# A change to a kernel

A Trainium2 kernel in Tile for eight cores. Each change is traced through the code before it is run; then its result is given, and at the end why.

## The inputs

From the reference program:

~~~python
kernel_name = 'mk_macaron_d1_jaxref_r4_a2a419'
~~~

The reference program's inputs, by name, type and shape, before any split over the cores:

~~~text
L0_attn_x: bfloat16 [4, 2048, 256]
L0_attn_Wq: bfloat16 [256, 256]
L0_attn_bq: bfloat16 [256]
L0_attn_Wk: bfloat16 [256, 256]
L0_attn_bk: bfloat16 [256]
L0_attn_Wv: bfloat16 [256, 256]
L0_attn_bv: bfloat16 [256]
L0_attn_Wo: bfloat16 [256, 256]
L0_attn_bo: bfloat16 [256]
L0_ffn_router_w: bfloat16 [256, 8]
L0_ffn_w1: bfloat16 [256, 1024]
L0_ffn_b1: bfloat16 [1024]
L0_ffn_w2: bfloat16 [1024, 256]
L0_ffn_b2: bfloat16 [256]
~~~

## The kernel

This version passes the check below.

~~~python
import numpy as np
import ml_dtypes
import concourse.bass as bass
import concourse.tile as tile
from concourse import mybir
from concourse.libnrt import PhysicalAddress, logical_to_physical_core_id
from concourse.kernels.custom_comms.operand import get_peer_info
ACT = mybir.ActivationFunctionType
ALU = mybir.AluOpType
AX = mybir.AxisListType
F32 = mybir.dt.float32
BF = mybir.dt.bfloat16
ET = mybir.EngineType
P = 128
D = 256
NH = 16
NT = 8
CT = 4
CW = CT * P
NF = 8
SCALE = 0.25
EPS = 1e-5
GC0 = 0.7978845608028654
GC1 = 0.044715
HOLD = 1.001
PE_COLS = 1800
SHIFT = 20.0
TINY = 1e-36
SUM_MIN = 1e-30
SUM_MAX = 1e33
def input_shard_spec():
    return {"L0_attn_x": (("core_a", "core_b"), "hbm", None)}
def _constants():
    half = 8
    inv = 1.0 / 10000.0 ** (np.arange(half, dtype=np.float32) / half)
    ang = np.outer(np.arange(2048, dtype=np.float32), inv)
    ang = np.concatenate([ang, ang], axis=-1)
    cs = np.concatenate([np.cos(ang), np.sin(ang)], axis=-1).astype(np.float32)
    table = np.zeros((8, 4, 32, 1024), np.float32)
    for r in range(8):
        own = cs[(r % 2) * 1024 : (r % 2 + 1) * 1024]
        own = own.reshape(P, NT, 32).transpose(2, 1, 0).reshape(32, 1024)
        table[r] = own
    ident = np.eye(P, dtype=np.float32).astype(ml_dtypes.bfloat16)
    fold = np.zeros((P, P), np.float32)
    for p in range(P):
        for m in range(P):
            if p // 32 == m // 32 and p % 16 == m % 16:
                fold[p, m] = 1.0
    fold = fold.astype(ml_dtypes.bfloat16)
    sel = np.zeros((P, 68), np.float32)
    for j in range(4):
        for d in range(16):
            sel[32 * j + d, 16 * j + d] = 1.0
        sel[32 * j + 16, 64 + j] = 1.0
    return table.reshape(1024, 1024), np.concatenate([ident, fold, sel.astype(ml_dtypes.bfloat16)], axis=1)
def _route(arm, dst_rank):
    rank = arm.logical % 8
    base = arm.logical - rank
    phys = logical_to_physical_core_id(base + dst_rank, arm.pa.node_id)
    info = get_peer_info(arm.pa, PhysicalAddress.from_phys(phys, node_id=arm.pa.node_id))
    return info.peer_pid, info.peer_routing_id, info.peer_dma_mask
def kernel(tc, ins, outs):
    nc = tc.nc
    table_np, mats_np = _constants()
    d_table = nc.inline_tensor(table_np, name="rope_table")
    d_mats = nc.inline_tensor(mats_np, name="mats_bf")
    pid = nc.sync.partition_id()
    x_in = ins["L0_attn_x"][0].rearrange("(p n) d -> p n d", n=NT)
    out_view = outs[0].rearrange("b (h p n) d -> (b h) p n d", h=2, n=NT)
    import contextlib
    with contextlib.ExitStack() as es:
        cp = es.enter_context(tc.sbuf_pool(name="const", bufs=1))
        wp = es.enter_context(tc.sbuf_pool(name="work", bufs=2))
        ptp = es.enter_context(tc.sbuf_pool(name="pt", bufs=6))
        ps_s = es.enter_context(tc.psum_pool(name="ps_s", bufs=3))
        ps_a = es.enter_context(tc.psum_pool(name="ps_a", bufs=1))
        ps_m = es.enter_context(tc.psum_pool(name="ps_m", bufs=1))
        def ctile(shape, dt, name):
            return cp.tile(shape, dt, name=name, tag=name)
        def pmisc(shape, dt, name):
            return ps_m.tile(shape, dt, name=name, tag="misc")
        def pacc(shape, dt, name):
            return ps_a.tile(shape, dt, name=name, tag="acc")
        def pbig(shape, dt, name):
            return ps_s.tile(shape, dt, name=name, tag="s")
        xp = [ctile([P, CT, D], BF, f"x{c}") for c in range(2)]
        wraw = {k: ctile([P, 2, D], BF, f"raw{k}") for k in ("Wk", "Wq", "Wv", "Wo")}
        mats = ctile([P, 2 * P + 68], BF, "mats")
        ident, fold, sel = mats[:, 0:P], mats[:, P : 2 * P], mats[:, 2 * P :]
        w1 = ctile([P, 2, 1024], BF, "w1")
        w2 = ctile([P, NF, D], BF, "w2")
        b1r = ctile([NF, P], BF, "b1r")
        blk = ctile([NF, NF, P], BF, "blk")
        rw = ctile([P, 2, 8], BF, "rw")
        rope = ctile([P, 1024], F32, "rope")
        rows = ctile([1, 5, D], BF, "rows")
        def wview(k):
            return ins[k].rearrange("(c p) f -> p c f", p=P)
        nc.sync.dma_start(out=xp[0][:, 0:2, :], in_=x_in[:, 0:2, :])
        nc.scalar.dma_start(out=xp[0][:, 2:4, :], in_=x_in[:, 2:4, :])
        nc.sync.dma_start(out=mats[:], in_=d_mats[:, :])
        nc.scalar.dma_start(out=wraw["Wk"][:], in_=wview("L0_attn_Wk"))
        nc.sync.dma_start(out=wraw["Wq"][:], in_=wview("L0_attn_Wq"))
        nc.scalar.dma_start(out=w1[:], in_=wview("L0_ffn_w1"))
        nc.sync.dma_start(out=b1r[:], in_=ins["L0_ffn_b1"][:].rearrange("(t p) -> t p", p=P))
        nc.sync.dma_start(out=rw[:], in_=wview("L0_ffn_router_w"))
        nc.sync.dma_start(out=wraw["Wv"][:], in_=wview("L0_attn_Wv"))
        nc.sync.dma_start(out=wraw["Wo"][:], in_=wview("L0_attn_Wo"))
        nc.sync.dma_start(out=xp[1][:], in_=x_in[:, CT:, :])
        nc.sync.dma_start(out=w2[:], in_=wview("L0_ffn_w2"))
        nc.sync.dma_start(out=rope[:], in_=d_table[bass.ds(pid * P, P), :])
        for i, k in enumerate(["L0_ffn_b2", "L0_attn_bq", "L0_attn_bk", "L0_attn_bv", "L0_attn_bo"]):
            nc.gpsimd.dma_start(out=rows[0:1, i, :], in_=ins[k][:].unsqueeze(0))
        warm = ctile([P, CW], BF, "warm")
        nc.vector.memset(warm[:], 0.0)
        ones = ctile([1, CW], BF, "ones")
        nc.vector.memset(ones[:], 1.0)
        nhalf = ctile([P, CT], F32, "nhalf")
        nc.gpsimd.memset(nhalf[:], -0.5)
        va = [ctile([P, CT, NH, 32], BF, f"va{c}") for c in range(4)]
        kT = [ctile([P, 4, CW], BF, f"kT{c}") for c in range(4)]
        qT = [ctile([P, 4, CW], BF, f"qT{c}") for c in range(2)]
        b1 = ctile([P, NF], F32, "b1")
        wT = {}
        bqk = {k: ctile([P, 4], F32, f"P{k}") for k in ("bq", "bk")}
        bvb = ctile([P, D], F32, "bvb")
        x1 = [ctile([P, CT, D], F32, f"x1_{c}") for c in range(2)]
        x2 = ctile([P, NT, D], F32, "x2")
        part = [ctile([P, CW], F32, f"part{g}") for g in range(4)]
        recs = ctile([P, 4, NT, 4], F32, "recs")
        lim = ctile([P, 4], F32, "lim")
        onec = ctile([P, 1], F32, "onec")
        nc.gpsimd.memset(onec[:], 1.0)
        okc = ctile([1, 1], F32, "okc")
        oks = ctile([1, 8, 1], F32, "oks")
        bad = ctile([1, 1], mybir.dt.int32, "bad")
        euler = ctile([P, 1, 8], F32, "euler")
        nc.gpsimd.memset(euler[:], float(np.e))
        def ln_pair_stats(src, a, b, mv, st, tag, stats=True):
            r = wp.tile([P, 2], F32, name=f"rs{tag}{a}", tag="rs", bufs=6)
            for t in range(a, b) if stats else ():
                nc.vector.bn_stats(st[:, t, :], src[:, t, :])
            for t in range(a, b):
                nc.vector.bn_aggr(mv[:, t, :], st[:, t, :])
            (nc.vector if b - a == 1 else nc.gpsimd).tensor_scalar(r[:, : b - a], mv[:, a:b, 1], EPS, None, op0=ALU.add)
            nc.gpsimd.tensor_tensor(r[:, : b - a], r[:, : b - a], nhalf[:, : b - a], op=ALU.pow)
            return r
        def ln_pair_norm(src, dst, a, b, mv, r):
            for t in range(a, b):
                nc.vector.tensor_scalar(dst[:, t, :], src[:, t, :], mv[:, t, 0:1], r[:, t - a : t - a + 1],
                                  op0=ALU.subtract, op1=ALU.mult)
        def safe_sums():
            flat = recs[:].rearrange("p g t j -> p (g t j)")
            nc.vector.tensor_reduce(lim[:, 0:1], flat, axis=AX.X, op=ALU.min)
            nc.vector.tensor_reduce(lim[:, 1:2], flat, axis=AX.X, op=ALU.max)
            nc.vector.tensor_scalar(lim[:, 2:3], lim[:, 0:1], 1.0 / SUM_MAX, None, op0=ALU.is_ge)
            nc.vector.scalar_tensor_tensor(lim[:, 3:4], lim[:, 1:2], 1.0 / SUM_MIN, lim[:, 2:3],
                                           op0=ALU.is_le, op1=ALU.mult)
        def ln_gen(src, dst, n, tag, before=None, between=None):
            st = wp.tile([P, CT, 6], F32, name=f"st{tag}", tag="st")
            mv = wp.tile([P, CT, 2], F32, name=f"mv{tag}", tag="mv")
            rs = []
            for a in range(0, n, 2):
                b = min(a + 2, n)
                if before is not None:
                    for t in range(a, b):
                        before(t)
                rs.append(ln_pair_stats(src, a, b, mv, st, tag))
                yield 99
            if between is not None:
                between()
            for i, a in enumerate(range(0, n, 2)):
                ln_pair_norm(src, dst, a, min(a + 2, n), mv, rs[i])
                yield 99
        def layernorm(*args, **kw):
            run(ln_gen(*args, **kw))
        work = [0]
        def mm(out, lhsT, rhs, **kw):
            work[0] += rhs.free_size() * rhs.partition_size() // P
            nc.tensor.matmul(out, lhsT=lhsT, rhs=rhs, **kw)
        def tr(out, src, idn):
            work[0] += P
            nc.tensor.transpose(out, src, idn)
        def transpose_gen(src, n, tag, out, pool=None, copy=None):
            w = n * P
            dst = wp.tile([P, 2, w], BF, name=f"tT{tag}", tag=f"tT{n}")
            ps = (pool or pmisc)([P, 2, w], BF, f"tp{tag}")
            for t in range(n):
                if t == 2:
                    yield HOLD
                for c in range(2):
                    tr(ps[:, c, t * P : (t + 1) * P], src[:, t, c * P : (c + 1) * P], ident)
            (copy or nc.vector.tensor_copy)(dst[:], ps[:])
            out.append(dst)
            yield 99
        def transposed(*args, **kw):
            out = []
            run(transpose_gen(*args, out, **kw))
            return out[0]
        def router_mm(xnT, n, tag, lp):
            for t in range(n):
                for c in range(2):
                    mm(lp[:, t, :], lhsT=xnT[:, c, t * P : (t + 1) * P], rhs=rw[:, c, :],
                       start=(c == 0), stop=(c == 1))
            top = wp.tile([P, CT, 8], F32, name=f"rt{tag}", tag="rt")
            d = wp.tile([P, CT, 2], F32, name=f"rd{tag}", tag="rd")
            for t in range(n):
                nc.vector.max(top[:, t, :], lp[:, t, :])
            nc.vector.tensor_tensor(d[:, :n], top[:, :n, 0:2], top[:, :n, 0:1].to_broadcast([P, n, 2]), op=ALU.subtract)
            nc.gpsimd.tensor_tensor(d[:, :n], euler[:, :, 0:2].to_broadcast([P, n, 2]), d[:, :n], op=ALU.pow)
            return d
        def router_w(d, n, tag):
            z = wp.tile([P, CT, 1], F32, name=f"rz{tag}", tag="rz")
            w = wp.tile([P, CT, 1], F32, name=f"rw{tag}", tag="rwt", bufs=4)
            nc.vector.tensor_tensor(z[:, :n], d[:, :n, 0:1], d[:, :n, 1:2], op=ALU.add)
            nc.vector.reciprocal(z[:, :n], z[:, :n])
            nc.vector.scalar_tensor_tensor(d[:, :n], d[:, :n], 0.5, z[:, :n].to_broadcast([P, n, 2]),
                                           op0=ALU.mult, op1=ALU.mult)
            nc.vector.tensor_tensor(w[:, :n], d[:, :n, 0:1], d[:, :n, 1:2], op=ALU.add)
            return w
        def router_last(xnT, lp):
            top = wp.tile([P, 8], F32, name="toplast", tag="toplast", bufs=1)
            d = wp.tile([P, 4], F32, name="dlast", tag="dlast", bufs=1)
            for c in range(2):
                mm(lp[:, 0, :], lhsT=xnT[:, c, :], rhs=rw[:, c, :], start=(c == 0), stop=(c == 1))
            nc.vector.max(top[:], lp[:, 0, :])
            nc.vector.tensor_scalar(d[:, 0:2], top[:, 0:2], top[:, 0:1], None, op0=ALU.subtract)
            nc.gpsimd.tensor_tensor(d[:, 0:2], euler[:, 0, 0:2], d[:, 0:2], op=ALU.pow)
            return d
        def router_last_w(d):
            nc.vector.tensor_scalar(d[:, 2:3], d[:, 0:1], d[:, 1:2], 2.0, op0=ALU.add, op1=ALU.mult)
            nc.vector.reciprocal(d[:, 2:3], d[:, 2:3])
            nc.vector.tensor_scalar(d[:, 3:4], d[:, 1:2], d[:, 2:3], None, op0=ALU.mult)
            w = wp.tile([P, CT, 1], F32, name="wlast", tag="rwt", bufs=4)
            nc.vector.scalar_tensor_tensor(w[:, 0, :], d[:, 0:1], d[:, 2:3], d[:, 3:4], op0=ALU.mult, op1=ALU.add)
            return w
        def ffn2_mm(ps, hT, t):
            mm(ps, lhsT=ones[:, :P], rhs=rows[0:1, 0, :], start=True, stop=False)
            for f in range(NF):
                mm(ps, lhsT=hT[:, f, t * P : (t + 1) * P], rhs=w2[:, f, :], start=False, stop=(f == NF - 1))
                if f % 2 == 1 and f < NF - 1:
                    yield HOLD
        def run(gen):
            for _ in gen:
                pass
        def hidden_direct(xnT, tag, after):
            hT = wp.tile([P, NF, CW], BF, name=f"hT{tag}", tag="hT4", bufs=2)
            for f in range(NF):
                ps = pbig([P, CW], F32, f"hp{tag}{f}")
                for c in range(2):
                    nc.tensor.matmul(ps[:], lhsT=w1[:, c, f * P : (f + 1) * P], rhs=xnT[:, c, :],
                                     start=(c == 0), stop=(c == 1))
                nc.scalar.activation(hT[:, f, :], ps[:], ACT.Gelu_apprx_tanh, bias=b1[:, f : f + 1])
                after(f)
            return hT
        def hidden_last(xnT, tag):
            hT = wp.tile([P, NF, P], BF, name=f"hT{tag}", tag="hT1", bufs=1)
            for a in range(2):
                ps = hidden_bias[a]
                for f in range(4):
                    for c in range(2):
                        mm(ps[:, f, :], lhsT=w1[:, c, (4 * a + f) * P : (4 * a + f + 1) * P], rhs=xnT[:, c, :],
                           start=False, stop=(c == 1 and f == 3))
                nc.scalar.activation(hT[:, 4 * a : 4 * a + 4, :], ps[:], ACT.Gelu_apprx_tanh)
            return hT
        hidden_bias = []
        tail_ps = []
        def prep_hidden_bias():
            for a in range(2):
                ps = pbig([P, 4, P], F32, f"hplast{a}")
                mm(ps[:], lhsT=b1r[:], rhs=blk[:, 4 * a : 4 * a + 4, :], start=True, stop=False)
                hidden_bias.append(ps)
        def hidden_tanh(xnT, n, tag, out):
            w = n * P
            hT = wp.tile([P, NF, w], BF, name=f"hT{tag}", tag=f"hT{n}", bufs=2 if n == 4 else 1)
            k = 512 // w
            s = 2 * k
            npair = NF // s
            if npair == 1:
                for f0 in (0, k):
                    ps = pmisc([P, k, w], F32, f"hp{tag}{f0}")
                    for b in range(k):
                        if b == k // 2:
                            yield HOLD
                        for c in range(2):
                            mm(ps[:, b, :], lhsT=w1[:, c, (f0 + b) * P : (f0 + b + 1) * P], rhs=xnT[:, c, :],
                               start=(c == 0), stop=(c == 1))
                    nc.vector.tensor_tensor(hT[:, f0 : f0 + k, :], ps[:],
                                            b1[:, f0 : f0 + k].unsqueeze(2).to_broadcast([P, k, w]), op=ALU.add)
                    yield 199
                v = wp.tile([P, s, w], BF, name=f"gv{tag}", tag="gv")
                nc.vector.tensor_tensor(v[:], hT[:], hT[:], op=ALU.mult)
                nc.vector.tensor_scalar(v[:], v[:], GC1, 1.0, op0=ALU.mult, op1=ALU.add)
                nc.vector.tensor_tensor(v[:], v[:], hT[:], op=ALU.mult)
                yield 199
                th = wp.tile([P, s, w], BF, name=f"gt{tag}", tag="gt")
                nc.scalar.activation(th[:], v[:], ACT.Tanh, scale=GC0)
                work[0] -= PE_COLS // 2
                yield 199
                nc.vector.tensor_scalar(th[:], th[:], 1.0, 0.5, op0=ALU.add, op1=ALU.mult)
                nc.vector.tensor_tensor(hT[:], th[:], hT[:], op=ALU.mult)
                yield 99
                out.append(hT)
                return
            for p in range(npair + 1):
                cur = hT[:, p * s : (p + 1) * s, :] if p < npair else None
                old = hT[:, (p - 1) * s : p * s, :] if p > 0 else None
                for a in range(2):
                    if cur is not None:
                        f0 = p * s + a * k
                        ps = pmisc([P, k, w], F32, f"hp{tag}{f0}")
                        mms = [(b, c) for b in range(k) for c in range(2)]
                        for i, (b, c) in enumerate(mms):
                            if i == len(mms) // 2:
                                yield HOLD
                            mm(ps[:, b, :], lhsT=w1[:, c, (f0 + b) * P : (f0 + b + 1) * P], rhs=xnT[:, c, :],
                                             start=(c == 0), stop=(c == 1))
                        nc.vector.tensor_tensor(hT[:, f0 : f0 + k, :], ps[:],
                                                b1[:, f0 : f0 + k].unsqueeze(2).to_broadcast([P, k, w]), op=ALU.add)
                    else:
                        yield 99
                    if old is not None and a == 0:
                        nc.vector.tensor_scalar(v[:], v[:], GC1, 1.0, op0=ALU.mult, op1=ALU.add)
                        nc.vector.tensor_tensor(v[:], v[:], old, op=ALU.mult)
                    if old is not None and a == 1:
                        th = wp.tile([P, s, w], BF, name=f"gt{tag}{p}", tag="gt")
                        nc.scalar.activation(th[:], v[:], ACT.Tanh, scale=GC0)
                        work[0] -= PE_COLS // 2
                    if cur is not None and a == 1:
                        v = wp.tile([P, s, w], BF, name=f"gv{tag}{p}", tag="gv")
                        nc.gpsimd.tensor_tensor(v[:], cur, cur, op=ALU.mult)
                    yield 199
                if old is not None:
                    nc.vector.tensor_scalar(th[:], th[:], 1.0, 0.5, op0=ALU.add, op1=ALU.mult)
                    nc.vector.tensor_tensor(old, th[:], old, op=ALU.mult)
                yield 99
            out.append(hT)
        def prep_weight(ps, k):
            for i in range(2):
                for o in range(2):
                    tr(ps[:, i, o * P : (o + 1) * P], wraw[k][:, o, i * P : (i + 1) * P], ident)
        def prep_qk(k):
            ps = pbig([P, 2, D], BF, f"wps{k}")
            prep_weight(ps, k)
            t = ctile([P, 2, NH, 32], BF, f"T{k}")
            v = ps[:].rearrange("p c (h d) -> p c h d", d=16)
            nc.scalar.copy(t[:, :, :, 0:16], v)
            nc.scalar.activation(t[:, :, :, 16:24], v[:, :, :, 8:16], ACT.Copy, scale=-1.0)
            nc.scalar.copy(t[:, :, :, 24:32], v[:, :, :, 0:8])
            wT[k] = t
        def prep_vo():
            ps = pbig([P, 2, 2, D], BF, "wpsvo")
            t = ctile([P, 2, 2, D], BF, "Tvo")
            for i, k in enumerate(("Wv", "Wo")):
                prep_weight(ps[:, i], k)
                wT[k] = t[:, i]
            nc.vector.tensor_copy(t[:], ps[:])
        def prep_bias_rows():
            for i, k in ((1, "bq"), (2, "bk")):
                t = ctile([1, NH, 32], BF, f"T{k}")
                v = rows[0:1, i, :].rearrange("p (h d) -> p h d", d=16)
                nc.gpsimd.tensor_copy(t[:, :, 0:16], v)
                nc.gpsimd.tensor_scalar(t[:, :, 16:24], v[:, :, 8:16], -1.0, None, op0=ALU.mult)
                nc.gpsimd.tensor_copy(t[:, :, 24:32], v[:, :, 0:8])
                wT[k] = t
        def prep_bias():
            ps = pacc([P, 8 + D], F32, "bps")
            for i, k in ((0, "bq"), (1, "bk")):
                for g in range(4):
                    mm(ps[:, 4 * i + g : 4 * i + g + 1], lhsT=wT[k][0:1, 4 * g : 4 * g + 4, :],
                                     rhs=ones[0:1, 0:1], start=True, stop=True)
            mm(ps[:, 8:], lhsT=ones[0:1, :P], rhs=rows[0:1, 3, :], start=True, stop=True)
            def evacuate():
                nc.vector.tensor_copy(bqk["bq"][:], ps[:, 0:4])
                nc.vector.tensor_copy(bqk["bk"][:], ps[:, 4:8])
                nc.vector.tensor_copy(bvb[:], ps[:, 8:])
            return evacuate
        def proj_mm(w, g, xnT, ps):
            for i in range(2):
                mm(ps[:], lhsT=wT[w][:, i, 4 * g : 4 * g + 4, :], rhs=xnT[:, i, :],
                                 start=(i == 0), stop=(i == 1))
                if i == 0:
                    yield HOLD
        def k_group(c, g, xnT, pool):
            ps = pool([P, CW], F32, f"pk{c}{g}")
            yield from proj_mm("Wk", g, xnT, ps)
            nc.vector.scalar_tensor_tensor(kT[c][:, g, :], ps[:], bqk["bk"][:, g : g + 1],
                                           rope[:, c * CW : (c + 1) * CW], op0=ALU.add, op1=ALU.mult)
            yield 199
        def q_group_a(c, g, xnT, pool, out):
            ps = pool([P, CW], F32, f"pq{c}{g}")
            yield from proj_mm("Wq", g, xnT, ps)
            r = wp.tile([P, CW], BF, name=f"rp{c}{g}", tag="rp")
            nc.vector.scalar_tensor_tensor(r[:], ps[:], bqk["bq"][:, g : g + 1],
                                           rope[:, c * CW : (c + 1) * CW], op0=ALU.add, op1=ALU.mult)
            out.append(r)
        def q_group_b(c, g, r, pool, copy):
            ps = pool([P, CW], F32, f"pf{c}{g}")
            mm(ps[:], lhsT=fold, rhs=r[:], start=True, stop=True)
            copy(qT[c][:, g, :], ps[:])
        def q_group(c, g, xnT, pool):
            out = []
            yield from q_group_a(c, g, xnT, pool, out)
            yield 199
            q_group_b(c, g, out[0], pool, nc.vector.tensor_copy)
            yield 199
        def v_proj(c, xnT, pools):
            for t0, pool in ((0, pools[0]), (2, pools[1])):
                ps = pool([P, 2, D], F32, f"pv{c}{t0}")
                for b in range(2):
                    if b == 1:
                        yield HOLD
                    t = t0 + b
                    for i in range(2):
                        mm(ps[:, b, :], lhsT=xnT[:, i, t * P : (t + 1) * P], rhs=wT["Wv"][:, i, :],
                                         start=(i == 0), stop=(i == 1))
                for b in range(2):
                    nc.vector.tensor_tensor(va[c][:, t0 + b, :, 0:16], ps[:, b, :].rearrange("p (h d) -> p h d", d=16),
                                            bvb[:].rearrange("p (h d) -> p h d", d=16), op=ALU.add)
                yield 199
        def exchange(c):
            with tc.collective(replica_groups=[list(range(8))], shared_outs=[kT[2 + c][:], va[2 + c][:]], sems=1,
                               alternate_barrier_sems=True) as cc:
                (recv,) = cc.sems
                for arm in tc.SwitchCoreId([ET.Pool], n=128):
                    peer_pid, rid, mask = _route(arm, (arm.logical % 8) ^ 1)
                    cc.remote_dma(kT[2 + c][:], kT[c][:], remote_sem=recv, pid=peer_pid, routing_id=rid, dma_engine_mask=mask)
                    cc.remote_dma(va[2 + c][:], va[c][:], remote_sem=recv, pid=peer_pid, routing_id=rid, dma_engine_mask=mask)
                    n = 2 * bin(mask).count("1")
                    cc.wait_inc(recv, n, acquire=[kT[2 + c][:], va[2 + c][:]])
        def share_flag():
            with tc.collective(replica_groups=[list(range(8))], shared_outs=[oks[:]], sems=1) as cc:
                (recv,) = cc.sems
                cc.remote_dma_broadcast_einops(oks[:], okc[:], remote_sem=recv, repeat="R p f -> S p R f")
                cc.wait_inc(recv, 16, acquire=[oks[:]])
        def gather(y, rbuf, t0, n, last=False, redo=False):
            q = nc.gpsimd if redo else nc.sync
            (nc.scalar if last else q).dma_start(out=out_view[0][:, t0 : t0 + n, :], in_=y[:])
            with tc.collective(replica_groups=[list(range(8))], shared_outs=[rbuf[:]], sems=1,
                               alternate_barrier_sems=True) as cc:
                (recv,) = cc.sems
                for arm in tc.SwitchCoreId([ET.Pool, ET.SP], n=128):
                    rank = arm.logical % 8
                    if rank == 0:
                        total = 0
                        for r in range(1, 8):
                            src = PhysicalAddress.from_phys(
                                logical_to_physical_core_id(arm.logical + r, arm.pa.node_id), node_id=arm.pa.node_id)
                            total += bin(get_peer_info(src, arm.pa).peer_dma_mask).count("1")
                        cc.wait_entry_barrier(synchronizes=[])
                        cc.wait_inc(recv, total, acquire=[rbuf[:]])
                        q.dma_start(out=out_view[1:8, :, t0 : t0 + n, :].rearrange("r p n d -> p r n d"), in_=rbuf[:])
                    else:
                        peer_pid, rid, mask = _route(arm, 0)
                        cc.remote_dma(rbuf[:, rank - 1], y[:], remote_sem=recv, pid=peer_pid, routing_id=rid,
                                      dma_engine_mask=mask)
        def mk_batches():
            out = []
            def seg(name, q0, n, kts, partial):
                m = 512 // n
                for g in range(4):
                    for i in range(0, len(kts), m):
                        out.append(dict(seg=name, q0=q0, n=n, g=g, kts=kts[i : i + m], first=i == 0,
                                        last=i + m >= len(kts), partial=partial))
            seg(0, 0, 512, list(range(0, 4)), 0)
            seg(1, 0, 512, list(range(8, 12)), 1)
            seg(2, 0, 512, list(range(4, 8)) + list(range(12, 16)), 2)
            seg(3, 512, 256, list(range(16)), None)
            seg(4, 768, 128, list(range(16)), None)
            seg(5, 896, 128, list(range(16)), None)
            for k, b in enumerate(out):
                b["id"] = k
            return out
        batches = mk_batches()
        acc_now = [None]
        def emit_qk(b, extra=0):
            n, g = b["n"], b["g"]
            tiles = [pbig([P, 2, CW], F32, f"s{b['id']}_{x}") for x in range(2)]
            for x in range(extra):
                nc.tensor.matmul(tiles[0][:, x % 2, :], lhsT=warm[:, :P], rhs=warm[:], start=True, stop=True)
            for m, kt in enumerate(b["kts"]):
                kc, kk = divmod(kt, CT)
                for j in range(4):
                    nc.tensor.matmul(tiles[j // 2][:, j % 2, m * n : (m + 1) * n],
                                     lhsT=kT[kc][32 * j : 32 * j + 32, g, kk * P : (kk + 1) * P],
                                     rhs=qT[b["q0"] // CW][32 * j : 32 * j + 32, g, b["q0"] % CW : b["q0"] % CW + n],
                                     start=True, stop=True, tile_position=(32 * j, 0))
            b["s"] = tiles
        def emit_exp(b):
            b["p"] = []
            for x in range(2):
                pt = ptp.tile([P, 2, CW], BF, name=f"p{b['id']}_{x}", tag="pt")
                nc.scalar.activation(pt[:], b["s"][x][:], ACT.Exp, scale=SCALE, bias=-SHIFT)
                b["p"].append(pt)
        def emit_pv(b):
            n, g = b["n"], b["g"]
            if b["first"]:
                acc_now[0] = ps_a.tile([P, CW], F32, name=f"acc{b['id']}", tag="acc")
            acc = acc_now[0]
            for m, kt in enumerate(b["kts"]):
                kc, kk = divmod(kt, CT)
                for j in range(4):
                    nc.tensor.matmul(acc[32 * j : 32 * j + 32, :n], lhsT=va[kc][:, kk, 4 * g + j, :],
                                     rhs=b["p"][j // 2][:, j % 2, m * n : (m + 1) * n],
                                     start=(b["first"] and m == 0), stop=(b["last"] and m == len(b["kts"]) - 1),
                                     tile_position=(0, 32 * j))
            if not b["last"]:
                return None
            with tc.high_priority():
                if b["partial"] == 0:
                    nc.vector.tensor_copy(part[g][:], acc[:])
                    return None
                if b["partial"] == 1:
                    nc.vector.tensor_tensor(part[g][:], acc[:], part[g][:], op=ALU.add)
                    return None
                fin = wp.tile([P, CW], BF, name=f"fin{b['id']}", tag="fin", bufs=4)
                if b["partial"] == 2:
                    nc.vector.scalar_tensor_tensor(fin[:], acc[:], TINY, part[g][:], op0=ALU.add, op1=ALU.add)
                else:
                    nc.vector.tensor_scalar(fin[:, :n], acc[:, :n], TINY, None, op0=ALU.add)
                return fin
        ctx_of = {}
        done_g = {}
        def norm_gen(fin, t0, n, g, name):
            if g == 0:
                ctx_of[t0] = wp.tile([P, n, D], BF, name=f"ctx{name}", tag=f"ctx{n}", bufs=1)
            ctx = ctx_of[t0]
            yield 99
            ps = pmisc([P, n, 68], F32, f"nz{name}{g}")
            for t in range(n):
                mm(ps[:, t, :], lhsT=fin[:, t * P : (t + 1) * P], rhs=sel, start=True, stop=True)
            rec = recs[:, g, t0 : t0 + n, :]
            nc.vector.reciprocal(rec, ps[:, :, 64:68])
            nc.vector.tensor_tensor(
                ctx[:, :, g * 64 : (g + 1) * 64].rearrange("p t (j d) -> p t j d", d=16),
                ps[:, :, 0:64].rearrange("p t (j d) -> p t j d", d=16),
                rec.unsqueeze(3).to_broadcast([P, n, 4, 16]), op=ALU.mult)
            done_g[t0] = done_g.get(t0, 0) + 1
        def warm_up(ps, n):
            for i in range(n):
                mm(ps[:], lhsT=warm[:, :P], rhs=warm[:], start=True, stop=True)
        def exact_head(t, g, j, dst):
            rows_j = slice(32 * j, 32 * j + 32)
            tag = f"e{t}{g}{j}"
            mx = wp.tile([P, 4], F32, name=f"mx{tag}", tag="mx")
            ss = []
            for x in range(2):
                s = pbig([P, 2, CW], F32, f"s{tag}{x}")
                for y in range(2):
                    mm(s[:, y, :], lhsT=qT[t // CT][rows_j, g, (t % CT) * P : (t % CT + 1) * P],
                                     rhs=kT[2 * x + y][rows_j, g, :], start=True, stop=True, tile_position=(32 * j, 0))
                nc.vector.tensor_reduce(mx[:, x : x + 1], s[:].rearrange("p a w -> p (a w)"), axis=AX.X, op=ALU.max)
                ss.append(s)
            nc.vector.tensor_tensor(mx[:, 2:3], mx[:, 0:1], mx[:, 1:2], op=ALU.max)
            nc.vector.tensor_scalar(mx[:, 3:4], mx[:, 2:3], -SCALE, None, op0=ALU.mult)
            acc = pacc([P, 32], F32, f"acc{tag}")
            for x in range(2):
                pt = ptp.tile([P, 2, CW], BF, name=f"p{tag}{x}", tag="pt")
                nc.scalar.activation(pt[:], ss[x][:], ACT.Exp, scale=SCALE, bias=mx[:, 3:4])
                tp = pmisc([P, 2, CW], BF, f"tp{tag}{x}")
                for kt in range(8):
                    c, kk = divmod(kt, CT)
                    tr(tp[:, c, kk * P : (kk + 1) * P], pt[:, c, kk * P : (kk + 1) * P], ident)
                pT = ptp.tile([P, 2, CW], BF, name=f"pT{tag}{x}", tag="pt")
                nc.vector.tensor_copy(pT[:], tp[:])
                for kt in range(8):
                    c, kk = divmod(kt, CT)
                    mm(acc[:], lhsT=pT[:, c, kk * P : (kk + 1) * P], rhs=va[2 * x + c][:, kk, 4 * g + j, :],
                                     start=(x == 0 and kt == 0), stop=(x == 1 and kt == 7))
            nc.vector.reciprocal(mx[:, 0:1], acc[:, 16:17])
            nc.vector.tensor_scalar(dst, acc[:, 0:16], mx[:, 0:1], None, op0=ALU.mult)
        def finish_gen(t0, n, last, rbuf, mark=""):
            tag = f"q{t0}{mark}"
            out = []
            yield from transpose_gen(ctx_of[t0], n, f"c{tag}", out)
            cT = out[0]
            if last:
                warm_up(tail_ps[0], 1)
            for a in range(0, n, 2):
                k = min(2, n - a)
                ps = pmisc([P, k, D], F32, f"po{tag}{a}")
                for b in range(k):
                    t = a + b
                    mm(ps[:, b, :], lhsT=ones[:, :P], rhs=rows[0:1, 4, :], start=True, stop=False)
                    for i in range(2):
                        mm(ps[:, b, :], lhsT=cT[:, i, t * P : (t + 1) * P], rhs=wT["Wo"][:, i, :],
                                         start=False, stop=(i == 1))
                    if b < k - 1:
                        yield HOLD
                T = t0 + a
                nc.vector.tensor_tensor(x2[:, T : T + k, :], ps[:], x1[T // CT][:, T % CT : T % CT + k, :], op=ALU.add)
                yield 99
            if last:
                prep_hidden_bias()
                warm_up(tail_ps[0], 6)
            src = x2[:, t0 : t0 + n, :]
            xn = wp.tile([P, n, D], BF, name=f"xn{tag}", tag=f"xn{n}", bufs=2 if n == 4 else 1)
            yield from ln_gen(src, xn, n, tag, between=safe_sums if last else None)
            yield 99
            if last:
                xnT = transposed(xn, n, tag)
                lp = pmisc([P, CT, 8], F32, f"lp{tag}")
                d = router_last(xnT, lp)
                hT = hidden_last(xnT, tag)
                w = router_last_w(d)
                cnt = pacc([1, 1], F32, "cnt")
                mm(cnt[:], lhsT=lim[:, 3:4], rhs=onec[:], start=True, stop=True)
                nc.scalar.copy(okc[:], cnt[:])
                share_flag()
            else:
                out = []
                yield from transpose_gen(xn, n, tag, out)
                xnT = out[0]
                lp = pmisc([P, CT, 8], F32, f"lp{tag}")
                d = router_mm(xnT, n, tag, lp)
                yield 99
                out = []
                yield from hidden_tanh(xnT, n, tag, out)
                hT = out[0]
                w = router_w(d, n, tag)
            y = wp.tile([P, n, D], BF, name=f"y{tag}", tag=f"yq{t0}", bufs=1)
            for t in range(n):
                ps = pmisc([P, D], F32, f"fp{tag}{t}")
                yield from ffn2_mm(ps[:], hT, t)
                nc.vector.scalar_tensor_tensor(y[:, t, :], ps[:], w[:, t, :], x2[:, t0 + t, :],
                                               op0=ALU.mult, op1=ALU.add)
                yield 99
            gather(y, rbuf, t0, n, last, bool(mark))
        def chunk1_gen(hT, wl):
            w = wl[0]
            pss = {}
            for t0 in range(0, CT, 2):
                ps = pmisc([P, 2, D], F32, f"fpB{t0}")
                for b in range(2):
                    yield from ffn2_mm(ps[:, b, :], hT, t0 + b)
                    if b == 0:
                        yield HOLD
                for b in range(2):
                    nc.vector.scalar_tensor_tensor(x1[1][:, t0 + b, :], ps[:, b, :], w[:, t0 + b, :], xp[1][:, t0 + b, :],
                                                   op0=ALU.mult, op1=ALU.add)
                yield 99
            xn = wp.tile([P, CT, D], BF, name="anB", tag="xn4", bufs=2)
            yield from ln_gen(x1[1], xn, CT, "aB")
            yield 99
            out = []
            yield from transpose_gen(xn, CT, "aB", out)
            an = out[0]
            for g in range(4):
                yield from k_group(1, g, an, pmisc)
            yield from v_proj(1, an, (pmisc, pmisc))
            exchange(1)
            for g in range(4):
                yield from q_group(1, g, an, pmisc)
        rbufs = {t0: ctile([P, 7, n, D], BF, f"rbuf{t0}") for t0, n in ((0, 4), (4, 2), (6, 1), (7, 1))}
        with tc.manual_schedule(engines={ET.PE, ET.Activation, ET.DVE, ET.Pool}):
            wps = pacc([P, CW], F32, "warmps")
            dummy = wp.tile([P, 1], F32, name="dummy", tag="dummy", bufs=1)
            nc.scalar.activation(dummy[:], warm[:, 0:1], ACT.Gelu_apprx_tanh)
            warm_up(wps, 8)
            def half_transpose(src, dst, ps, h, copy):
                for t in range(2 * h, 2 * h + 2):
                    for c in range(2):
                        nc.tensor.transpose(ps[:, c, (t % 2) * P : (t % 2 + 1) * P], src[:, t, c * P : (c + 1) * P], ident)
                copy(dst[:, :, h * 2 * P : (h + 1) * 2 * P], ps[:])
            xn = wp.tile([P, CT, D], BF, name="xnA", tag="xn4", bufs=2)
            st = wp.tile([P, CT, 6], F32, name="stA", tag="st")
            mv = wp.tile([P, CT, 2], F32, name="mvA", tag="mv")
            xnT = wp.tile([P, 2, CW], BF, name="tTA", tag="tT4")
            r0 = ln_pair_stats(xp[0], 0, 2, mv, st, "A")
            r1 = ln_pair_stats(xp[0], 2, 4, mv, st, "A")
            prep_qk("Wk")
            prep_qk("Wq")
            ln_pair_norm(xp[0], xn, 0, 2, mv, r0)
            ln_pair_norm(xp[0], xn, 2, 4, mv, r1)
            half_transpose(xn, xnT, pmisc([P, 2, 2 * P], BF, "tpA0"), 0, nc.vector.tensor_copy)
            warm_up(wps, 1)
            half_transpose(xn, xnT, pbig([P, 2, 2 * P], BF, "tpA1"), 1, nc.vector.tensor_copy)
            b1ps = pmisc([P, NF], BF, "b1ps")
            nc.tensor.transpose(b1ps[:], b1r[:], ident[:NF, :NF])
            nc.scalar.copy(b1[:], b1ps[:])
            prep_bias_rows()
            warm_up(wps, 1)
            prep_vo()
            pss = []
            def ffn2_f(hT, f, t):
                nc.tensor.matmul(pss[t], lhsT=hT[:, f, t * P : (t + 1) * P], rhs=w2[:, f, :],
                                 start=False, stop=(f == NF - 1))
            def bias2(t):
                nc.tensor.matmul(pss[t], lhsT=ones[:, :P], rhs=rows[0:1, 0, :], start=True, stop=False)
            keep = {}
            xnB = wp.tile([P, CT, D], BF, name="xnB", tag="xn4", bufs=2)
            def after(f):
                if f == 0:
                    lp = pmisc([P, CT, 8], F32, "lpA")
                    keep["d"] = router_mm(xnT, CT, "A", lp)
                    nc.gpsimd.tensor_copy(blk[:], ident[0:NF, 0:NF].unsqueeze(2).to_broadcast([NF, NF, P]))
                if f == 1:
                    keep["evac"] = prep_bias()
                if f == 3:
                    keep["evac"]()
                    stB = wp.tile([P, CT, 6], F32, name="stB", tag="st")
                    mvB = wp.tile([P, CT, 2], F32, name="mvB", tag="mv")
                    rB = [ln_pair_stats(xp[1], a, a + 2, mvB, stB, "B") for a in (0, 2)]
                    keep["w"] = router_w(keep["d"], CT, "A")
                    for a in (0, 2):
                        ln_pair_norm(xp[1], xnB, a, a + 2, mvB, rB[a // 2])
                    for c in range(2):
                        nc.gpsimd.memset(va[c][:, :, :, 16:32], 1.0)
            hA = hidden_direct(xnT, "A", after)
            w = keep["w"]
            pss.extend([pmisc([P, D], F32, "fpA0")[:], pacc([P, D], F32, "fpA1")[:]])
            bias2(0)
            bias2(1)
            for f in range(NF):
                ffn2_f(hA, f, 0)
                ffn2_f(hA, f, 1)
            xnTB = transposed(xnB, CT, "B", pool=pbig, copy=nc.scalar.copy)
            pair = [pbig([P, D], F32, f"fpA{t}") for t in (2, 3)]
            pss.extend([p[:] for p in pair])
            for t in (2, 3):
                bias2(t)
                for f in range(NF):
                    ffn2_f(hA, f, t)
            def residual(t):
                nc.vector.scalar_tensor_tensor(x1[0][:, t, :], pss[t], w[:, t, :], xp[0][:, t, :],
                                               op0=ALU.mult, op1=ALU.add)
            xn = wp.tile([P, CT, D], BF, name="anA", tag="anA", bufs=1)
            an = wp.tile([P, 2, CW], BF, name="anT", tag="anT", bufs=1)
            sta = wp.tile([P, CT, 6], F32, name="sta", tag="st")
            mva = wp.tile([P, CT, 2], F32, name="mva", tag="mv")
            ra = {}
            for t in (0, 1):
                residual(t)
            ra[0] = ln_pair_stats(x1[0], 0, 2, mva, sta, "a")
            residual(2)
            ra[2] = ln_pair_stats(x1[0], 2, 3, mva, sta, "a")
            ln_pair_norm(x1[0], xn, 0, 1, mva, ra[0])
            residual(3)
            nc.vector.bn_stats(sta[:, 3, :], x1[0][:, 3, :])
            ln_pair_norm(x1[0], xn, 1, 2, mva, ra[0][:, 1:2])
            ra[3] = ln_pair_stats(x1[0], 3, 4, mva, sta, "a", stats=False)
            ln_pair_norm(x1[0], xn, 2, 3, mva, ra[2])
            rq = []
            def after_b(f):
                if f == 2:
                    half_transpose(xn, an, pmisc([P, 2, 2 * P], BF, "tpa0"), 0, nc.vector.tensor_copy)
                    ln_pair_norm(x1[0], xn, 3, 4, mva, ra[3])
                if f == 5:
                    half_transpose(xn, an, pacc([P, 2, 2 * P], BF, "tpa1"), 1, nc.vector.tensor_copy)
                if f == 6:
                    run(q_group_a(0, 0, an, pmisc, rq))
                if f == 7:
                    run(k_group(0, 0, an, pbig))
            hB = hidden_direct(xnTB, "B", after_b)
            nc.scalar.activation(dummy[:], nhalf[:, 0:1], ACT.Exp)
            q_group_b(0, 0, rq[0], pacc, nc.vector.tensor_copy)
            emit_qk(batches[0])
            emit_exp(batches[0])
            run(v_proj(0, an, (pmisc, pacc)))
            def router_b_gen():
                lp = pmisc([P, CT, 8], F32, "lpB")
                d = router_mm(xnTB, CT, "B", lp)
                yield 99
                yield 99
                yield 99
                wB.append(router_w(d, CT, "B"))
                yield 99
            wB = []
            def start_gen():
                yield from k_group(0, 1, an, pmisc)
                yield from q_group(0, 1, an, pmisc)
                yield from k_group(0, 2, an, pmisc)
                yield from k_group(0, 3, an, pmisc)
                exchange(0)
                yield from q_group(0, 2, an, pmisc)
                yield from q_group(0, 3, an, pmisc)
            queue = [start_gen(), router_b_gen(), chunk1_gen(hB, wB)]
            safe = [True]
            debt = [0]
            def dummies():
                debt[0] = max(debt[0] + PE_COLS - 2 * CW - work[0], -CW // 2)
                work[0] = 0
                extra = min(max(round(debt[0] / CW), 0), 3)
                debt[0] -= extra * CW
                return extra
            skip = [0]
            def pump(budget):
                if skip[0]:
                    skip[0] -= 1
                    return
                while queue and budget > 0:
                    try:
                        cost = next(queue[0])
                        safe[0] = cost != HOLD
                        skip[0] = 1 if cost == 199 else 0
                        budget -= cost
                    except StopIteration:
                        safe[0] = True
                        queue.pop(0)
            def pump_norm():
                if norms and safe[0] and next(norms[0], None) is None:
                    norms.pop(0)
                    skip[0] = 0
                    return True
                return False
            seg_t = {2: (0, 4), 3: (4, 2), 4: (6, 1), 5: (7, 1)}
            norms = []
            for k, b in enumerate(batches):
                if k > 0:
                    emit_exp(b)
                if k + 1 < len(batches):
                    emit_qk(batches[k + 1], dummies())
                else:
                    tail_ps.append(pbig([P, CW], F32, "tailps"))
                    warm_up(tail_ps[0], 3)
                pump(2)
                fin = emit_pv(b)
                if fin is not None:
                    t0, n = seg_t[b["seg"]]
                    norms.append(norm_gen(fin, t0, n, b["g"], f"n{t0}"))
                    if b["g"] == 3:
                        def late(t0=t0, n=n, direct=(t0 == 7)):
                            while done_g.get(t0, 0) < 4:
                                yield 99
                            yield 99
                            yield from finish_gen(t0, n, direct, rbufs[t0])
                        queue.append(late())
                if not pump_norm():
                    pump(1)
            nc.scalar.activation(dummy[:], nhalf[:, 0:1], ACT.Gelu_apprx_tanh)
            while norms:
                pump_norm()
                if not safe[0]:
                    pump(1)
            warm_up(tail_ps[0], 2)
            while queue:
                pump(1000)
            nc.vector.tensor_reduce(lim[0:1, 0:1], oks[:].rearrange("p r f -> p (r f)"), axis=AX.X, op=ALU.min)
            nc.vector.tensor_scalar(bad[:], lim[0:1, 0:1], P - 0.5, None, op0=ALU.is_lt)
        unsafe = nc.values_load(bad[:], min_val=0, max_val=1)
        with tc.If(unsafe != 0, preferred_fallthrough_block=False):
            for t in range(NT):
                t0, n = next((a, b) for a, b in ((0, 4), (4, 2), (6, 1), (7, 1)) if a <= t < a + b)
                if t == t0:
                    ctx_of[t0] = wp.tile([P, n, D], BF, name=f"ctxr{t0}", tag=f"ctx{n}", bufs=1)
                for h in range(NH):
                    g, j = divmod(h, 4)
                    exact_head(t, g, j, ctx_of[t0][:, t - t0, h * 16 : h * 16 + 16])
                if t == t0 + n - 1:
                    run(finish_gen(t0, n, False, rbufs[t0], "r"))
~~~

## The check

Each version is built for the chip and then run in the instruction-level simulator with its race detector on. The run must end, and the outputs must be finite and agree with the reference within bounds. A version can fail by a data race, a semaphore race, a deadlock, NaN or inf, wrong values, a read of memory that it has not written, or a refusal by the build. The simulator fills memory that was never written with NaN and refuses most reads of bytes that still belong to an earlier tile. Tile gives a tile its slot at its first write; tiles of one tag take their slots in the order in which the code first writes them, while other ready work may be reordered; a deadlock over slots is found when the kernel is built.

## Change 1, to the kernel above

~~~diff
--- before.py
+++ after.py
@@ -524,7 +524,7 @@
         done_g = {}
         def norm_gen(fin, t0, n, g, name):
             if g == 0:
-                ctx_of[t0] = wp.tile([P, n, D], BF, name=f"ctx{name}", tag=f"ctx{n}", bufs=1)
+                ctx_of[t0] = wp.tile([P, n, D], BF, name=f"ctx{name}", tag=f"ctxq{t0}", bufs=1)
             ctx = ctx_of[t0]
             yield 99
             ps = pmisc([P, n, 68], F32, f"nz{name}{g}")
@@ -590,7 +590,7 @@
                         yield HOLD
                 T = t0 + a
                 nc.vector.tensor_tensor(x2[:, T : T + k, :], ps[:], x1[T // CT][:, T % CT : T % CT + k, :], op=ALU.add)
-                yield 99
+                yield 199 if a + 2 < n else 99
             if last:
                 prep_hidden_bias()
                 warm_up(tail_ps[0], 6)
@@ -639,7 +639,7 @@
                 for b in range(2):
                     nc.vector.scalar_tensor_tensor(x1[1][:, t0 + b, :], ps[:, b, :], w[:, t0 + b, :], xp[1][:, t0 + b, :],
                                                    op0=ALU.mult, op1=ALU.add)
-                yield 99
+                yield 199 if t0 == 0 else 99
             xn = wp.tile([P, CT, D], BF, name="anB", tag="xn4", bufs=2)
             yield from ln_gen(x1[1], xn, CT, "aB")
             yield 99
@@ -799,13 +799,16 @@
                         safe[0] = True
                         queue.pop(0)
             def pump_norm():
-                if norms and safe[0] and next(norms[0], None) is None:
-                    norms.pop(0)
-                    skip[0] = 0
-                    return True
+                if norms and safe[0]:
+                    started[0] = next(norms[0], None) is not None
+                    if not started[0]:
+                        norms.pop(0)
+                        skip[0] = 0
+                        return True
                 return False
             seg_t = {2: (0, 4), 3: (4, 2), 4: (6, 1), 5: (7, 1)}
             norms = []
+            started = [False]
             for k, b in enumerate(batches):
                 if k > 0:
                     emit_exp(b)
@@ -814,7 +817,8 @@
                 else:
                     tail_ps.append(pbig([P, CW], F32, "tailps"))
                     warm_up(tail_ps[0], 3)
-                pump(2)
+                if not (norms and started[0] and safe[0]):
+                    pump(2)
                 fin = emit_pv(b)
                 if fin is not None:
                     t0, n = seg_t[b["seg"]]
@@ -843,7 +847,7 @@
             for t in range(NT):
                 t0, n = next((a, b) for a, b in ((0, 4), (4, 2), (6, 1), (7, 1)) if a <= t < a + b)
                 if t == t0:
-                    ctx_of[t0] = wp.tile([P, n, D], BF, name=f"ctxr{t0}", tag=f"ctx{n}", bufs=1)
+                    ctx_of[t0] = wp.tile([P, n, D], BF, name=f"ctxr{t0}", tag=f"ctxq{t0}", bufs=1)
                 for h in range(NH):
                     g, j = divmod(h, 4)
                     exact_head(t, g, j, ctx_of[t0][:, t - t0, h * 16 : h * 16 + 16])
~~~

### Trace

1. The hunks, in order.
 - `norm_gen`: the ctx tag goes from `ctx{n}` to `ctxq{t0}`. Tags ctx4, ctx2 and ctx1 become ctxq0, ctxq4, ctxq6 and ctxq7, all bufs=1.
 - `finish_gen`: the yield after the x2 add becomes 199 when `a + 2 < n`, which holds only for n=4, a=0.
 - `chunk1_gen`: the yield after the first pair becomes 199.
 - `pump_norm`: records `started[0]`; the list is created beside `norms`.
 - Batch loop: `pump(2)` is skipped when a norm has started and `safe[0]` is true.
 - Redo block: `ctxr` takes the tag `ctxq{t0}`.

2. Space. Tiles t0=6 and t0=7 shared one 1·256·2 = 512 B slot, and each now has its own, so growth is 512 B.
 - Const: x 4096, raw 4096, mats about 672, w1 and w2 8192, b1r/blk/rw 2336, rope 4096, rows 2560, warm and ones 2048, va 16384, kT 16384, qT 8192, bvb 1024, x1/x2/part 24576, recs 512, T tiles 8192, rbufs 28672, small ones about 350. This gives about 132.4 kB.
 - pt: 6·2048 = 12288.
 - Work: tT 7168, hT 22528, gv and gt 8192, rp 2048, fin 4096, ctx 4096 with the new slot, xn 5632, y 4096, anA and anT 4096, small ones about 1250. This gives about 63.2 kB.
 - The total is about 207,850 B against about 212,800 B, leaving about 5 kB. The small tiles were already rounded up to 32 B, so the 512 B fits.

3. Does any ctx tile share a slot wrongly? Shapes per tag are [P,4,D], [P,2,D], [P,1,D], [P,1,D]. `rbufs` and the redo tuple use the same t0 values 0, 4, 6, 7, so each `ctxr` has the shape of its first owner. The first owner's last reader is the `tr` in `transpose_gen(ctx_of[t0]...)`, emitted before the redo block because `while queue: pump(1000)` drains everything. The old coupling, where the t0=7 write had to wait for the t0=6 transposes, is gone. No new wait appears.

4. Does `yield 199 if a + 2 < n else 99` parse as intended? It yields the value of the conditional. 199 is not HOLD, so `safe[0]` is true, and `ps` has been read by the add just before. A norm's `pmisc` tile may then take the single misc slot. In `chunk1_gen` both `scalar_tensor_tensor` reads of `ps` also precede the yield.

5. Can the added skip in chunk1 make K, V or Q late for a batch? Batches per segment are 16, 16, 32, 32, 16, 16 (m = 1, 1, 1, 2, 4, 4), so the total is 128. Each trip calls pump(2), which takes up to two HOLDs or HOLD plus one large yield, then pump(1).
 - start_gen: k0 takes H,199 and skips its second pump. k1 and k2 finish q(0,1), k3 and k4 the K groups, k5 the exchange and q(0,2) start, k6 its end, k7 and k8 q(0,3).
 - The router takes k9 and k10. `wB.append` runs in the second pump of k10, and chunk1 starts at k11, so `wl[0]` exists.
 - chunk1's first pair has 7 HOLDs: k11 HH,H; k12 HH,H; k13 H,199. The second pump of k13 is now skipped.
 - Second pair: k14 HH,H; k15 HH,H; k16 H,99. Formerly k13's second pump took one H, the seventh came at the end of k15, and the 99 came in k16's first pump. Both versions stand at the same point after that pump.

6. Onward from there. The second pump of k16 through k18 does the layer norm and its extra yield. k19 transposes and begins k(1,0). k20 to k23 write kT[1] groups 0 to 3. k24 and k25 write va[1]. k26 runs `exchange(1)`. k26 to k33 write qT[1]. The first `emit_qk` readers are:
 - `emit_qk` of batch 32 (kT[1]) at k31, after k20.
 - Batch 36 (kT[3]) emitted at k35, after k26.
 - Batch 64 (qT[1]) emitted at k63, after k27; its group 3 comes at batch 88.
 Every read has its writer earlier in code order.

7. Can skipped pump(2) calls delay those writers? `fin` is None for partial 0 and 1, so the first norm is appended at k39 (segment 2, g=0 spans 32..39). The queue of producers emptied by k34. Only finish generators can be delayed, and no attention batch reads their outputs.

8. Can the scheduler stall? Trip k39: `pump_norm` runs the generator to its 99, so `started[0]` is True and it returns False, then pump(1). Trip k40: pump(2) is skipped, `safe[0]` is unchanged, `pump_norm` runs again, gets None, pops, and sets `started[0]` False. One skip per norm. If pump(1) ends in HOLD, `safe[0]` is False, the guard fails, pump(2) runs and moves the open bank forward. Neither branch can hold both sides still.

9. Segment 2's end: at k63 the g=3 norm and `late` are appended, and `late` yields 99 on done_g=3. k64 finishes the norm. k65 enters the ready branch. In `finish_gen` the longest HOLD run is three, in `ffn2_mm`, so safe returns within about two trips. `fin` has four slots and new ones appear at most every four batches, so no slot cycle forms.

10. Is the closure name bound? `started` is a kernel-local list assigned before the loop's first call, and `started[0] = ...` does not rebind it. The post-loop `while norms` calls `pump_norm` while safe and `pump(1)` otherwise. `skip[0]` is 0 after a HOLD, so that pump advances.

11. Does the misc bank ever nest? The norm allocates `ps` only on its second resume, which needs `safe[0]`. Each HOLD in `finish_gen` marks an open tile, and every 99 or 199 follows its evacuation. The router's `lp` is read by `nc.vector.max` before the yield. PSUM stays single-owner.

12. `work` totals shift, so `dummies()` may return other values, capped by `min(max(...), 3)`. The warm matmuls write `tiles[0][:, x % 2, :]` before the real ones with start=True on the same engine. Matmuls complete in program order, and the data is overwritten.

13. Collective order comes from the FIFO queue: exchange(0), exchange(1), gathers 0, 4, 6, `share_flag`, gather 7. Only the surrounding batch positions move. `safe_sums` still runs after all sixteen norms, since the last `late` needs four done and earlier norms are popped first.

14. Weighing: no fault was found. The riskiest new access is the norm's misc-bank write at the changed trip positions, closed by `if norms and safe[0]:` together with the evacuations before each 199. The remaining doubt is the space margin and timing around the collectives. The forecast is a pass.

Verdict before the run: it passes the check (chance of passing: 90 in 100).

### Result

The version passed the check.

## Why change 1 passed

A near version deadlocked:

~~~text
concourse.bass_interp.DeadlockException: Deadlock detected!
Tile ctxn7_4591 (needed by I-4797, InstTensorTensor from kernel.py::535) is waiting for a slot of tag 'ctx1' of pool 'work' (bufs=1); all of that tag's slots are held by ctxn6_3811.
Tile tpcq6_4822 (needed by I-4823, InstMatmult from kernel.py::184) is waiting for a slot of tag 'misc' of pool 'ps_m' (bufs=1); all of that tag's slots are held by nzn70_4794.
If the tiles on a line above must be live at the same time, raise bufs= for their tag or give some of them another tag.
Core 0, ins I-4824, InstMatmult from kernel.py::184 deadlocked waiting for instruction I-4823, InstMatmult from kernel.py::184 to start in instruction I-4824
[cut]
~~~

From that version to this one:

~~~diff
--- before.py
+++ after.py
@@ -525,5 +525,5 @@
         def norm_gen(fin, t0, n, g, name):
             if g == 0:
-                ctx_of[t0] = wp.tile([P, n, D], BF, name=f"ctx{name}", tag=f"ctx{n}", bufs=1)
+                ctx_of[t0] = wp.tile([P, n, D], BF, name=f"ctx{name}", tag=f"ctxq{t0}", bufs=1)
             ctx = ctx_of[t0]
             yield 99
@@ -848,5 +848,5 @@
                 t0, n = next((a, b) for a, b in ((0, 4), (4, 2), (6, 1), (7, 1)) if a <= t < a + b)
                 if t == t0:
-                    ctx_of[t0] = wp.tile([P, n, D], BF, name=f"ctxr{t0}", tag=f"ctx{n}", bufs=1)
+                    ctx_of[t0] = wp.tile([P, n, D], BF, name=f"ctxr{t0}", tag=f"ctxq{t0}", bufs=1)
                 for h in range(NH):
                     g, j = divmod(h, 4)
~~~

The change could most easily break where segment 5's first norm meets the unfinished output work of segment 4. The near version differs only in the ctx tags. There, `ctx{n}` gave ctxn6 and ctxn7 one slot of 'ctx1', with bufs=1.

The message shows the cycle. The ctx multiply I-4797, which writes ctxn7_4591, needs the slot held by ctxn6_3811. That slot is freed only after `transpose_gen(ctx_of[t0]...)` has read ctxn6. Those transposes write tpcq6_4822, which needs the single 'misc' slot held by nzn70_4794. The last reader of nzn70 is that same multiply.

Tags are served in code order, and nzn70 was written ahead of tpcq6. The `safe[0]` test does not prevent this: it keeps a norm out of a half-filled misc tile but does not see the ctx slot.

`tag=f"ctxq{t0}"` gives t0=6 and t0=7 their own slots. The multiply can then run, nzn70 is released, and tpcq6 follows. The skipped `pump(2)` likely lets norm 7 get ahead of that transpose; no printed run isolates it. The rule, a tile waits for a slot of its tag until the holder's readers finish, comes from the message and the kernel's `bufs=1` lines.

On a chip. No chip run of this version is shown, and a pass in the simulator leaves that open.

The trace in hindsight. The forecast was right. Step 3 decided it: it saw that the t0=7 write no longer waits for the t0=6 transposes. It did not join that to the single misc slot, and step 11 checked only open tiles, so the cycle was never stated. Step 14 named the misc write as riskiest but credited `if norms and safe[0]:`, which does not protect this case; the separate ctx tags do.

The recount gives the same batch ids, the same seven HOLDs and about 207.9 kB. The result settles step 2's space margin, and for the simulator only the doubt about collective timing.

To carry over. When a change moves work of one generator relative to another, list every bufs=1 tag both use and check for a hold-and-wait pair, here ctx against misc, as well as tiles left open at a yield.
